# Finer-grained prefetch order on the sync queue, and a rebased count for the MLP copy semaphore

A Trainium2 kernel in raw Bass, reviewed for correctness before it was run.

## The reference

~~~python
import numpy as np
import jax
import jax.numpy as jnp
def _softmax(x, axis=-1):
    return jax.nn.softmax(x, axis=axis)
def _gelu(x):
    return jax.nn.gelu(x, approximate=True)
def _silu(x):
    return jax.nn.silu(x)
def _sigmoid(x):
    return jax.nn.sigmoid(x)
def _layernorm(x, axis=-1, eps=1e-05):
    m = jnp.mean(x, axis=axis, keepdims=True)
    v = jnp.var(x, axis=axis, keepdims=True)
    return (x - m) / jnp.sqrt(v + eps)
def _scatter_add(tgt, idx, src, axis=0):
    return tgt.at[idx].add(src)
def _segment_sum(src, seg, n):
    return jax.ops.segment_sum(src, seg, n)
kernel_name = 'mk_dlrm_tower_d1_rec_r8_f29b60'
def setup_inputs(seed: int=0):
    np.random.seed(seed)
    _w = jnp.asarray
    def _rec_inputs():
        import jax
        import jax.numpy as jnp
        _tk = jax.random.key(seed)
        ids = jnp.stack([jax.random.randint(jax.random.fold_in(_tk, 200 + f), (2048,), 0, v, jnp.int32) for f, v in enumerate([1000, 125000, 12500, 1250, 12500, 1000, 1250, 1000, 1000, 1000, 12500, 1000, 1250, 1250, 1250, 1000, 1000, 12500, 1250, 1250, 1000, 1000, 1250, 1000, 1250, 12500])], axis=1)
        tbl_0 = 0.05 * jax.random.normal(jax.random.fold_in(_tk, 500 + 0), (1000, 128), jnp.float32)
        tbl_1 = 0.05 * jax.random.normal(jax.random.fold_in(_tk, 500 + 1), (125000, 128), jnp.float32)
        tbl_2 = 0.05 * jax.random.normal(jax.random.fold_in(_tk, 500 + 2), (12500, 128), jnp.float32)
        tbl_3 = 0.05 * jax.random.normal(jax.random.fold_in(_tk, 500 + 3), (1250, 128), jnp.float32)
        tbl_4 = 0.05 * jax.random.normal(jax.random.fold_in(_tk, 500 + 4), (12500, 128), jnp.float32)
        tbl_5 = 0.05 * jax.random.normal(jax.random.fold_in(_tk, 500 + 5), (1000, 128), jnp.float32)
        tbl_6 = 0.05 * jax.random.normal(jax.random.fold_in(_tk, 500 + 6), (1250, 128), jnp.float32)
        tbl_7 = 0.05 * jax.random.normal(jax.random.fold_in(_tk, 500 + 7), (1000, 128), jnp.float32)
        tbl_8 = 0.05 * jax.random.normal(jax.random.fold_in(_tk, 500 + 8), (1000, 128), jnp.float32)
        tbl_9 = 0.05 * jax.random.normal(jax.random.fold_in(_tk, 500 + 9), (1000, 128), jnp.float32)
        tbl_10 = 0.05 * jax.random.normal(jax.random.fold_in(_tk, 500 + 10), (12500, 128), jnp.float32)
        tbl_11 = 0.05 * jax.random.normal(jax.random.fold_in(_tk, 500 + 11), (1000, 128), jnp.float32)
        tbl_12 = 0.05 * jax.random.normal(jax.random.fold_in(_tk, 500 + 12), (1250, 128), jnp.float32)
        tbl_13 = 0.05 * jax.random.normal(jax.random.fold_in(_tk, 500 + 13), (1250, 128), jnp.float32)
        tbl_14 = 0.05 * jax.random.normal(jax.random.fold_in(_tk, 500 + 14), (1250, 128), jnp.float32)
        tbl_15 = 0.05 * jax.random.normal(jax.random.fold_in(_tk, 500 + 15), (1000, 128), jnp.float32)
        tbl_16 = 0.05 * jax.random.normal(jax.random.fold_in(_tk, 500 + 16), (1000, 128), jnp.float32)
        tbl_17 = 0.05 * jax.random.normal(jax.random.fold_in(_tk, 500 + 17), (12500, 128), jnp.float32)
        tbl_18 = 0.05 * jax.random.normal(jax.random.fold_in(_tk, 500 + 18), (1250, 128), jnp.float32)
        tbl_19 = 0.05 * jax.random.normal(jax.random.fold_in(_tk, 500 + 19), (1250, 128), jnp.float32)
        tbl_20 = 0.05 * jax.random.normal(jax.random.fold_in(_tk, 500 + 20), (1000, 128), jnp.float32)
        tbl_21 = 0.05 * jax.random.normal(jax.random.fold_in(_tk, 500 + 21), (1000, 128), jnp.float32)
        tbl_22 = 0.05 * jax.random.normal(jax.random.fold_in(_tk, 500 + 22), (1250, 128), jnp.float32)
        tbl_23 = 0.05 * jax.random.normal(jax.random.fold_in(_tk, 500 + 23), (1000, 128), jnp.float32)
        tbl_24 = 0.05 * jax.random.normal(jax.random.fold_in(_tk, 500 + 24), (1250, 128), jnp.float32)
        tbl_25 = 0.05 * jax.random.normal(jax.random.fold_in(_tk, 500 + 25), (12500, 128), jnp.float32)
        _rk = jax.random.fold_in(_tk, 7)
        r_dense_features = -0.000520686 + 1.00062 * jax.random.normal(jax.random.fold_in(_rk, 101), (2048, 128), jnp.float32)
        W_top1 = 0.0405887 * jax.random.normal(jax.random.fold_in(_tk, 801), (607, 512), jnp.float32)
        W_top2 = 0.0441942 * jax.random.normal(jax.random.fold_in(_tk, 802), (512, 256), jnp.float32)
        W_top3 = 0.0625 * jax.random.normal(jax.random.fold_in(_tk, 803), (256, 1), jnp.float32)
        b_top1 = jnp.zeros((512,), jnp.float32)
        b_top2 = jnp.zeros((256,), jnp.float32)
        return (r_dense_features, ids, tbl_0, tbl_1, tbl_2, tbl_3, tbl_4, tbl_5, tbl_6, tbl_7, tbl_8, tbl_9, tbl_10, tbl_11, tbl_12, tbl_13, tbl_14, tbl_15, tbl_16, tbl_17, tbl_18, tbl_19, tbl_20, tbl_21, tbl_22, tbl_23, tbl_24, tbl_25, W_top1, b_top1, W_top2, b_top2, W_top3)
    r_dense_features, ids, tbl_0, tbl_1, tbl_2, tbl_3, tbl_4, tbl_5, tbl_6, tbl_7, tbl_8, tbl_9, tbl_10, tbl_11, tbl_12, tbl_13, tbl_14, tbl_15, tbl_16, tbl_17, tbl_18, tbl_19, tbl_20, tbl_21, tbl_22, tbl_23, tbl_24, tbl_25, W_top1, b_top1, W_top2, b_top2, W_top3 = _rec_inputs()
    def _L0_rec_setup():
        import jax, jax.numpy as jnp
        import numpy as np
        F = 26
        N = F + 1
        _TRIU_I, _TRIU_J = np.triu_indices(N, k=1)
        key = jax.random.key(seed)
        k1, k2 = jax.random.split(key)
        B, D = (2048, 128)
        dense_features = jax.random.normal(k1, (B, D), dtype=jnp.float32)
        sparse_features = jax.random.normal(k2, (B, F, D), dtype=jnp.float32)
        return {'dense_features': dense_features, 'sparse_features': sparse_features}
    _L0_rec_all = _L0_rec_setup()
    _L0_rec_in = {k: v for k, v in _L0_rec_all.items() if k in ()}
    del _L0_rec_all
    return {'r_dense_features': r_dense_features, 'ids': ids, 'tbl_0': tbl_0, 'tbl_1': tbl_1, 'tbl_2': tbl_2, 'tbl_3': tbl_3, 'tbl_4': tbl_4, 'tbl_5': tbl_5, 'tbl_6': tbl_6, 'tbl_7': tbl_7, 'tbl_8': tbl_8, 'tbl_9': tbl_9, 'tbl_10': tbl_10, 'tbl_11': tbl_11, 'tbl_12': tbl_12, 'tbl_13': tbl_13, 'tbl_14': tbl_14, 'tbl_15': tbl_15, 'tbl_16': tbl_16, 'tbl_17': tbl_17, 'tbl_18': tbl_18, 'tbl_19': tbl_19, 'tbl_20': tbl_20, 'tbl_21': tbl_21, 'tbl_22': tbl_22, 'tbl_23': tbl_23, 'tbl_24': tbl_24, 'tbl_25': tbl_25, 'W_top1': W_top1, 'b_top1': b_top1, 'W_top2': W_top2, 'b_top2': b_top2, 'W_top3': W_top3}
def reference(r_dense_features, ids, tbl_0, tbl_1, tbl_2, tbl_3, tbl_4, tbl_5, tbl_6, tbl_7, tbl_8, tbl_9, tbl_10, tbl_11, tbl_12, tbl_13, tbl_14, tbl_15, tbl_16, tbl_17, tbl_18, tbl_19, tbl_20, tbl_21, tbl_22, tbl_23, tbl_24, tbl_25, W_top1, b_top1, W_top2, b_top2, W_top3):
    import jax
    import jax.numpy as jnp
    def _L0_rec_ref(dense_features, sparse_features):
        import jax, jax.numpy as jnp
        import numpy as np
        F = 26
        N = F + 1
        _TRIU_I, _TRIU_J = np.triu_indices(N, k=1)
        combined = jnp.concatenate([dense_features[:, None, :], sparse_features], axis=1)
        interactions = jnp.einsum('bnd,bmd->bnm', combined, combined)
        interactions_flat = interactions[:, _TRIU_I, _TRIU_J]
        return jnp.concatenate([dense_features, interactions_flat], axis=1)
    e = jnp.stack([tbl_0[ids[:, 0]], tbl_1[ids[:, 1]], tbl_2[ids[:, 2]], tbl_3[ids[:, 3]], tbl_4[ids[:, 4]], tbl_5[ids[:, 5]], tbl_6[ids[:, 6]], tbl_7[ids[:, 7]], tbl_8[ids[:, 8]], tbl_9[ids[:, 9]], tbl_10[ids[:, 10]], tbl_11[ids[:, 11]], tbl_12[ids[:, 12]], tbl_13[ids[:, 13]], tbl_14[ids[:, 14]], tbl_15[ids[:, 15]], tbl_16[ids[:, 16]], tbl_17[ids[:, 17]], tbl_18[ids[:, 18]], tbl_19[ids[:, 19]], tbl_20[ids[:, 20]], tbl_21[ids[:, 21]], tbl_22[ids[:, 22]], tbl_23[ids[:, 23]], tbl_24[ids[:, 24]], tbl_25[ids[:, 25]]], axis=1)
    z = _L0_rec_ref(r_dense_features, e)
    z = z.reshape(z.shape[0], -1)
    h = jnp.concatenate([z, r_dense_features], axis=1)
    h = jnp.maximum(h @ W_top1 + b_top1, 0.0)
    h = jnp.maximum(h @ W_top2 + b_top2, 0.0)
    y = h @ W_top3
    return y
_drawn_inputs = setup_inputs
def setup_inputs(seed=0):
    import zlib
    import numpy as np
    out = dict(_drawn_inputs(seed))
    spreads = {'b_top1': (0.0, 0.1), 'b_top2': (0.0, 0.1)}
    factors = {}
    for name, (base, spread) in spreads.items():
        noise = np.random.default_rng([zlib.crc32(name.encode()), seed]).standard_normal(out[name].shape)
        drawn = base * np.exp(spread * noise) if base else spread * noise
        out[name] = jnp.asarray(drawn.astype(out[name].dtype))
    for name, factor in factors.items():
        out[name] = (out[name] * factor).astype(out[name].dtype)
    return out
~~~

## The kernel before

This version passed the check below.

~~~python
from contextlib import ExitStack
import numpy as np
import concourse.bass as bass
from concourse import mybir
F32 = mybir.dt.float32
I32 = mybir.dt.int32
ALU = mybir.AluOpType
ACT = mybir.ActivationFunctionType
P = 128
TABLES = 26
N = TABLES + 1
B = 2048
TILE_COUNT = B // P
GROUP = 256
GROUPS = B // GROUP
TILES = GROUP // P
SLOTS = 2 * TILES
HALF = N // 2
UNITS = HALF + 1
CHUNKS = -(-UNITS // 4)
H1, H2 = 512, 256
H1_CHUNKS, H2_CHUNKS = H1 // P, H2 // P
BLOCK = 4
BLOCK_COLS = BLOCK * N
TILE_BLOCKS = P // BLOCK
GROUP_BLOCKS = GROUP // BLOCK
BANK_BLOCKS = 512 // BLOCK_COLS
ROUND_BLOCKS = 2 * BANK_BLOCKS
TILE_ROUNDS = TILE_BLOCKS // ROUND_BLOCKS
ROUNDS = TILES * TILE_ROUNDS
PER_BANK = 4
TILE_BANKS = -(-N // PER_BANK)
TRANSPOSE_USES = TILES * TILE_BANKS
MLP_USES = H1_CHUNKS + H2_CHUNKS + 1
WIDE = 32
def dlrm_tower(nc, dense, ids, tables, w1_dense, w1_again, w1_units, b1, w2, b2, w3, identity, late_rows, y):
    ctx = ExitStack()
    with ctx:
        def sb(name, shape, dtype):
            return ctx.enter_context(nc.sbuf_tensor(name, shape, dtype))
        def ps(name, shape):
            return ctx.enter_context(nc.psum_tensor(name, shape, F32))
        def sem(name):
            return ctx.enter_context(nc.semaphore(name))
        identity_sb = sb("identity_sb", [P, P], F32)
        late_sb = sb("late_sb", [P, HALF], I32)
        w1d_sb = sb("w1d_sb", [P, H1], F32)
        w1a_sb = sb("w1a_sb", [P, H1], F32)
        w1u_sb = sb("w1u_sb", [P, CHUNKS, H1], F32)
        w2_sb = sb("w2_sb", [P, H1_CHUNKS, H2], F32)
        w3_sb = sb("w3_sb", [P, H2_CHUNKS], F32)
        b1_sb = sb("b1_sb", [P, H1_CHUNKS], F32)
        b2_sb = sb("b2_sb", [P, H2_CHUNKS], F32)
        ids_sb = sb("ids_sb", [P, SLOTS, TABLES], I32)
        rows = sb("rows", [P, SLOTS, N, P], F32)
        embed_t = sb("embed_t", [P, SLOTS, P, WIDE], F32)
        units = sb("units", [P, UNITS, GROUP_BLOCKS], F32)
        packed = sb("packed", [P, CHUNKS, BLOCK, GROUP_BLOCKS], F32)
        hidden1 = sb("hidden1", [P, H1_CHUNKS, GROUP], F32)
        hidden2 = sb("hidden2", [P, H2_CHUNKS, GROUP], F32)
        y_sb = sb("y_sb", [1, B], F32)
        transpose_ps = ps("transpose_ps", [P, 2, PER_BANK, P])
        gram_ps = ps("gram_ps", [P, 4, 512])
        mlp_ps = ps("mlp_ps", [P, 2, 512])
        weights_loaded = sem("weights_loaded")
        const_loaded = sem("const_loaded")
        ids_loaded = [sem(f"ids_loaded{i}") for i in range(SLOTS)]
        gathered = [sem(f"gathered{i}") for i in range(SLOTS)]
        dense_loaded = [sem(f"dense_loaded{i}") for i in range(SLOTS)]
        padding_zeroed = sem("padding_zeroed")
        w1_summed = sem("w1_summed")
        gathers_begun = sem("gathers_begun")
        rounds_begun = sem("rounds_begun")
        transposed = sem("transposed")
        embed_even = sem("embed_even")
        embed_odd = sem("embed_odd")
        gram_ready = sem("gram_ready")
        late_copied = sem("late_copied")
        early_copied = sem("early_copied")
        units_packed = sem("units_packed")
        mlp_ready = sem("mlp_ready")
        mlp_copied = sem("mlp_copied")
        y_stored = sem("y_stored")
        PACK_DMAS = 16
        GATHERS = 16 * TABLES
        def features(u):
            return range(PER_BANK * u, min(N, PER_BANK * (u + 1)))
        def gram_slot(i):
            b = 2 * (i % 2)
            return gram_ps[:, b:b + 2, 0:BANK_BLOCKS * BLOCK_COLS].rearrange("p a (q s m) -> p a q s m", s=BLOCK, m=N)
        def unit_slot(s, r, first, last):
            at = units[32 * s:32 * s + 32, first:last, r * ROUND_BLOCKS:(r + 1) * ROUND_BLOCKS]
            return at.rearrange("p k (a q) -> p a q k", a=2)
        block = ctx.enter_context(nc.Block())
        @block.sync
        def _(sp):
            def load_tile(i, slot, first):
                t = SLOTS * i + slot
                if not first:
                    sp.wait_ge(gathered[slot], GATHERS * i)
                    sp.wait_ge(transposed, TILE_BANKS * (SLOTS * (i - 1) + slot + 1))
                sp.dma_start(ids_sb[:, slot, :], ids[bass.ds(t * P, P), :]).then_inc(ids_loaded[slot], 16)
                sp.dma_start(rows[:, slot, 0, :], dense[bass.ds(t * P, P), :]).then_inc(dense_loaded[slot], 16)
            def pack(g):
                sp.wait_ge(early_copied, ROUNDS * (g + 1))
                for s in range(BLOCK):
                    for j in range(4):
                        some = len(range(j, UNITS, 4))
                        sp.dma_start(packed[32 * j:32 * j + 32, 0:some, s, :],
                                     units[32 * s:32 * s + 32, j:UNITS:4, :]).then_inc(units_packed, 16)
            for slot in range(SLOTS):
                load_tile(0, slot, True)
            sp.dma_start(identity_sb[:, :], identity).then_inc(const_loaded, 16)
            sp.dma_start(late_sb[:, :], late_rows).then_inc(const_loaded, 16)
            sp.dma_start(w1d_sb[:, :], w1_dense).then_inc(weights_loaded, 16)
            sp.dma_start(w1a_sb[:, :], w1_again).then_inc(weights_loaded, 16)
            sp.dma_start(w1u_sb[:, 0:CHUNKS - 1, :],
                         w1_units[0:(CHUNKS - 1) * P, :].rearrange("(c p) h -> p c h", p=P)).then_inc(weights_loaded, 16)
            sp.dma_start(w1u_sb[0:64, CHUNKS - 1, :], w1_units[(CHUNKS - 1) * P:, :]).then_inc(weights_loaded, 16)
            sp.dma_start(b1_sb[:, :], b1).then_inc(weights_loaded, 16)
            sp.dma_start(w2_sb[:, :, :], w2.rearrange("(c p) h -> p c h", p=P)).then_inc(weights_loaded, 16)
            sp.dma_start(b2_sb[:, :], b2).then_inc(weights_loaded, 16)
            sp.dma_start(w3_sb[:, :], w3).then_inc(weights_loaded, 16)
            pack(0)
            pack(1)
            with sp.Fori(1, GROUPS // 2) as i:
                for slot in range(SLOTS):
                    load_tile(i, slot, False)
                pack(2 * i)
                pack(2 * i + 1)
            sp.wait_ge(mlp_copied, MLP_USES * GROUPS)
            sp.dma_start(y.rearrange("(a b) c -> a (b c)", a=1), y_sb[0:1, :]).then_inc(y_stored, 16)
            sp.wait_ge(y_stored, 16)
        @block.gpsimd
        def _(pool):
            def gather(i, slot):
                pool.wait_ge(ids_loaded[slot], 16 * (i + 1))
                pool.sem_inc(gathers_begun, 1)
                for f in range(TABLES):
                    nc.gpsimd.indirect_dma_start(
                        rows[:, slot, 1 + f, :], None, tables[f],
                        bass.IndirectOffsetOnAxis(ids_sb[:, slot, f:f + 1], 0)).then_inc(gathered[slot], 16)
            with pool.Fori(0, TILE_COUNT // SLOTS) as i:
                for slot in range(SLOTS):
                    gather(i, slot)
        def copy_transposes(copy, t2, u, buf):
            f = features(u)
            bank = (t2 * TILE_BANKS + u) % 2
            out = embed_t[:, buf * TILES + t2, :, f[0]:f[-1] + 1].rearrange("p b n -> p n b")
            return copy(out, transpose_ps[:, bank, 0:len(f), :])
        @block.scalar
        def _(act):
            def embed_copies(g, buf):
                for v in range(TRANSPOSE_USES // 2):
                    use = 2 * v
                    act.wait_ge(transposed, TRANSPOSE_USES * g + use + 1)
                    copy_transposes(nc.scalar.copy, use // TILE_BANKS, use % TILE_BANKS, buf).then_inc(embed_even, 1)
            def mlp_copies(g):
                for m in range(MLP_USES):
                    act.wait_ge(mlp_ready, MLP_USES * g + m + 1)
                    src = mlp_ps[:, m % 2, 0:GROUP]
                    if m < H1_CHUNKS:
                        nc.scalar.activation(hidden1[:, m, :], src, ACT.Relu, bias=b1_sb[:, m:m + 1]).then_inc(mlp_copied, 1)
                    elif m < H1_CHUNKS + H2_CHUNKS:
                        c = m - H1_CHUNKS
                        nc.scalar.activation(hidden2[:, c, :], src, ACT.Relu, bias=b2_sb[:, c:c + 1]).then_inc(mlp_copied, 1)
                    else:
                        out = y_sb[0:1, bass.ds(g * GROUP, GROUP)].rearrange("p (q s) -> p s q", s=BLOCK)
                        nc.scalar.copy(out, src[0:1, :].rearrange("p (s q) -> p s q", s=BLOCK)).then_inc(mlp_copied, 1)
            def late_columns(g):
                for r in range(ROUNDS):
                    act.wait_ge(gram_ready, ROUNDS * g + r + 1)
                    for s in range(BLOCK):
                        last = nc.scalar.copy(unit_slot(s, r, 0, UNITS),
                                              gram_slot(r)[32 * s:32 * s + 32, :, :, s, HALF:N])
                    last.then_inc(late_copied, 1)
            act.wait_ge(weights_loaded, 16 * 8)
            embed_copies(0, 0)
            late_columns(0)
            with act.Fori(0, GROUPS // 2 - 1) as i:
                for half in range(2):
                    g = 2 * i + 1 + half
                    embed_copies(g, 1 - half)
                    mlp_copies(g - 1)
                    late_columns(g)
            embed_copies(GROUPS - 1, 1)
            mlp_copies(GROUPS - 2)
            late_columns(GROUPS - 1)
            mlp_copies(GROUPS - 1)
        @block.vector
        def _(dve):
            def embed_copies(g, buf):
                for v in range(TRANSPOSE_USES // 2):
                    use = 2 * v + 1
                    dve.wait_ge(transposed, TRANSPOSE_USES * g + use + 1)
                    copy_transposes(nc.vector.tensor_copy, use // TILE_BANKS, use % TILE_BANKS, buf).then_inc(embed_odd, 1)
            def early_columns(g):
                for r in range(ROUNDS):
                    dve.wait_ge(late_copied, ROUNDS * g + r + 1)
                    dve.sem_inc(rounds_begun, 1)
                    for s in range(BLOCK):
                        rows_taken = late_sb[32 * s:32 * s + 32, None, None, :].to_broadcast([32, 2, BANK_BLOCKS, HALF])
                        last = nc.vector.copy_predicated(unit_slot(s, r, 1, UNITS), rows_taken,
                                                         gram_slot(r)[32 * s:32 * s + 32, :, :, s, 0:HALF])
                    last.then_inc(early_copied, 1)
            dve.wait_ge(const_loaded, 32)
            for slot in range(SLOTS):
                last = nc.vector.memset(embed_t[:, slot, :, N:WIDE], 0.0)
            last.then_inc(padding_zeroed, 1)
            embed_copies(0, 0)
            dve.wait_ge(weights_loaded, 16 * 8)
            nc.vector.tensor_tensor(w1d_sb[:, :], w1d_sb[:, :], w1a_sb[:, :], ALU.add).then_inc(w1_summed, 1)
            early_columns(0)
            with dve.Fori(0, GROUPS // 2 - 1) as i:
                for half in range(2):
                    g = 2 * i + 1 + half
                    embed_copies(g, 1 - half)
                    early_columns(g)
            embed_copies(GROUPS - 1, 1)
            early_columns(GROUPS - 1)
        @block.tensor
        def _(pe):
            def transposes(pair, buf, first):
                g = 2 * pair + buf
                for t2 in range(TILES):
                    slot = buf * TILES + t2
                    pe.wait_ge(dense_loaded[slot], 16 * (pair + 1))
                    pe.wait_ge(gathered[slot], GATHERS * (pair + 1))
                    for u in range(TILE_BANKS):
                        use = t2 * TILE_BANKS + u
                        if not (first and use < 2):
                            pe.wait_ge((embed_even, embed_odd)[use % 2], TRANSPOSE_USES // 2 * g + use // 2)
                        for i, f in enumerate(features(u)):
                            last = nc.tensor.transpose(transpose_ps[:, use % 2, i, :], rows[:, slot, f, :], identity_sb[:, :])
                        last.then_inc(transposed, 1)
            def grams(g, buf, first):
                for r in range(ROUNDS):
                    if r % TILE_ROUNDS == 0:
                        done = (r // TILE_ROUNDS + 1) * TILE_BANKS
                        pe.wait_ge(embed_even, TRANSPOSE_USES // 2 * g + (done + 1) // 2)
                        pe.wait_ge(embed_odd, TRANSPOSE_USES // 2 * g + done // 2)
                    if not (first and r < 2):
                        pe.wait_ge(early_copied, ROUNDS * g + r - 1)
                    slot = buf * TILES + r // TILE_ROUNDS
                    for i in range(ROUND_BLOCKS):
                        b = (r % TILE_ROUNDS) * ROUND_BLOCKS + i
                        at = (i % BANK_BLOCKS) * BLOCK_COLS
                        last = nc.tensor.matmul(gram_ps[:, 2 * (r % 2) + i // BANK_BLOCKS, at:at + BLOCK_COLS],
                                                embed_t[:, slot, b * BLOCK:(b + 1) * BLOCK, :],
                                                embed_t[:, slot, b * BLOCK:(b + 1) * BLOCK, 0:N],
                                                start=True, stop=True)
                    last.then_inc(gram_ready, 1)
            def dense_columns(buf):
                whole = embed_t[:, buf * TILES:(buf + 1) * TILES, :, 0]
                return whole.rearrange("p t (q s) -> p s t q", s=BLOCK)
            def mlp(g, buf, first):
                pe.wait_ge(units_packed, 16 * PACK_DMAS * (g + 1))
                for m in range(MLP_USES):
                    out = mlp_ps[:, m % 2, 0:GROUP]
                    if not (first and m < 2):
                        need = {H1_CHUNKS: H1_CHUNKS, H1_CHUNKS + H2_CHUNKS: H1_CHUNKS + H2_CHUNKS}.get(m, m - 1 if m else 0)
                        pe.wait_ge(mlp_copied, MLP_USES * g + need)
                    if m < H1_CHUNKS:
                        h = slice(m * P, (m + 1) * P)
                        for c in range(CHUNKS):
                            k = P if c < CHUNKS - 1 else 64
                            nc.tensor.matmul(out, w1u_sb[0:k, c, h], packed[0:k, c, :, :], start=(c == 0), stop=False)
                        last = nc.tensor.matmul(out, w1d_sb[:, h], dense_columns(buf), start=False, stop=True)
                    elif m < H1_CHUNKS + H2_CHUNKS:
                        h = slice((m - H1_CHUNKS) * P, (m - H1_CHUNKS + 1) * P)
                        for c in range(H1_CHUNKS):
                            last = nc.tensor.matmul(out, w2_sb[:, c, h], hidden1[:, c, :], start=(c == 0), stop=(c == H1_CHUNKS - 1))
                    else:
                        for c in range(H2_CHUNKS):
                            last = nc.tensor.matmul(out[0:1, :], w3_sb[:, c:c + 1], hidden2[:, c, :],
                                                    start=(c == 0), stop=(c == H2_CHUNKS - 1))
                    last.then_inc(mlp_ready, 1)
            pe.wait_ge(const_loaded, 32)
            transposes(0, 0, True)
            pe.wait_ge(padding_zeroed, 1)
            grams(0, 0, True)
            pe.wait_ge(w1_summed, 1)
            pe.wait_ge(weights_loaded, 16 * 8)
            with pe.Fori(0, GROUPS // 2 - 1) as i:
                for half in range(2):
                    g, buf = 2 * i + 1 + half, 1 - half
                    transposes(i + half, buf, False)
                    mlp(g - 1, 1 - buf, False)
                    grams(g, buf, False)
            transposes(GROUPS // 2 - 1, 1, False)
            mlp(GROUPS - 2, 0, False)
            grams(GROUPS - 1, 1, False)
            mlp(GROUPS - 1, 1, False)
def unit_rows():
    def pair(i, j):
        i, j = min(i, j), max(i, j)
        return P + i * N - i * (i + 1) // 2 + (j - i - 1)
    seen, rows = set(), -np.ones((UNITS, 32), int)
    for k in range(UNITS):
        for n in range(N):
            m = k - 1 if k and k <= n < k + HALF else HALF + k
            if n != m and pair(n, m) not in seen:
                seen.add(pair(n, m))
                rows[k, n] = pair(n, m)
    assert len(seen) == N * (N - 1) // 2
    return rows.reshape(-1)
def by_partition(x):
    return np.ascontiguousarray(x.reshape(-1, P).T)
def kernel(**inputs):
    import concourse.bacc as bacc
    from concourse.bass_utils import run_bass_kernel_spmd
    a = {name: np.asarray(x) for name, x in inputs.items()}
    pairs = P + N * (N - 1) // 2
    w1 = a["W_top1"]
    where = unit_rows()
    w1_units = np.zeros((UNITS * 32, H1), w1.dtype)
    w1_units[where >= 0] = w1[where[where >= 0]]
    late = np.zeros((BLOCK, 32, HALF), np.int32)
    for k in range(1, UNITS):
        late[:, k:k + HALF, k - 1] = 1
    given = {
        "dense": a["r_dense_features"], "ids": a["ids"],
        **{f"table{f}": a[f"tbl_{f}"] for f in range(TABLES)},
        "w1_dense": np.ascontiguousarray(w1[0:P]), "w1_again": np.ascontiguousarray(w1[pairs:]), "w1_units": w1_units,
        "b1": by_partition(a["b_top1"]), "w2": a["W_top2"], "b2": by_partition(a["b_top2"]), "w3": by_partition(a["W_top3"]),
        "identity": np.eye(P, dtype=np.float32), "late_rows": late.reshape(P, HALF),
    }
    nc = bacc.Bacc("TRN2", target_bir_lowering=False, num_devices=1)
    aps = {n: nc.dram_tensor(n, x.shape, mybir.dt.from_np(x.dtype), kind="ExternalInput").ap() for n, x in given.items()}
    y = nc.dram_tensor("y", (B, 1), F32, kind="ExternalOutput").ap()
    tables = [aps.pop(f"table{f}") for f in range(TABLES)]
    dlrm_tower(nc, tables=tables, y=y, **aps)
    result = run_bass_kernel_spmd(nc, [given], core_ids=[0])
    return result.results[0]["y"]
~~~

## The change

The sync engine used to pack two groups before it reloaded any of the four input slots, so the next gathers started late. The new loop reloads the two slots of one half as soon as their transposes are done, then packs that half's group, so that the gathers for the next pair overlap the Gram and MLP work. The scalar engine also gives `mlp_copied` one increment at the start, and every wait on it is raised by one. `mlp` also drops its `first` argument, and no wait on the semaphore has a target of zero.

~~~diff
--- before.py
+++ after.py
@@ -120,16 +120,16 @@
             sp.dma_start(b1_sb[:, :], b1).then_inc(weights_loaded, 16)
             sp.dma_start(w2_sb[:, :, :], w2.rearrange("(c p) h -> p c h", p=P)).then_inc(weights_loaded, 16)
             sp.dma_start(b2_sb[:, :], b2).then_inc(weights_loaded, 16)
             sp.dma_start(w3_sb[:, :], w3).then_inc(weights_loaded, 16)
-            pack(0)
-            pack(1)
-            with sp.Fori(1, GROUPS // 2) as i:
-                for slot in range(SLOTS):
-                    load_tile(i, slot, False)
-                pack(2 * i)
-                pack(2 * i + 1)
-            sp.wait_ge(mlp_copied, MLP_USES * GROUPS)
+            with sp.Fori(0, GROUPS // 2 - 1) as i:
+                for half in range(2):
+                    for slot in range(half * TILES, (half + 1) * TILES):
+                        load_tile(i + 1, slot, False)
+                    pack(2 * i + half)
+            pack(GROUPS - 2)
+            pack(GROUPS - 1)
+            sp.wait_ge(mlp_copied, MLP_USES * GROUPS + 1)
             sp.dma_start(y.rearrange("(a b) c -> a (b c)", a=1), y_sb[0:1, :]).then_inc(y_stored, 16)
             sp.wait_ge(y_stored, 16)
         @block.gpsimd
         def _(pool):
@@ -173,8 +173,9 @@
                     for s in range(BLOCK):
                         last = nc.scalar.copy(unit_slot(s, r, 0, UNITS),
                                               gram_slot(r)[32 * s:32 * s + 32, :, :, s, HALF:N])
                     last.then_inc(late_copied, 1)
+            act.sem_inc(mlp_copied, 1)
             act.wait_ge(weights_loaded, 16 * 8)
             embed_copies(0, 0)
             late_columns(0)
             with act.Fori(0, GROUPS // 2 - 1) as i:
@@ -252,15 +253,14 @@
                     last.then_inc(gram_ready, 1)
             def dense_columns(buf):
                 whole = embed_t[:, buf * TILES:(buf + 1) * TILES, :, 0]
                 return whole.rearrange("p t (q s) -> p s t q", s=BLOCK)
-            def mlp(g, buf, first):
+            def mlp(g, buf):
                 pe.wait_ge(units_packed, 16 * PACK_DMAS * (g + 1))
                 for m in range(MLP_USES):
                     out = mlp_ps[:, m % 2, 0:GROUP]
-                    if not (first and m < 2):
-                        need = {H1_CHUNKS: H1_CHUNKS, H1_CHUNKS + H2_CHUNKS: H1_CHUNKS + H2_CHUNKS}.get(m, m - 1 if m else 0)
-                        pe.wait_ge(mlp_copied, MLP_USES * g + need)
+                    need = {H1_CHUNKS: H1_CHUNKS, H1_CHUNKS + H2_CHUNKS: H1_CHUNKS + H2_CHUNKS}.get(m, max(m - 1, 0))
+                    pe.wait_ge(mlp_copied, MLP_USES * g + need + 1)
                     if m < H1_CHUNKS:
                         h = slice(m * P, (m + 1) * P)
                         for c in range(CHUNKS):
                             k = P if c < CHUNKS - 1 else 64
@@ -284,14 +284,14 @@
             with pe.Fori(0, GROUPS // 2 - 1) as i:
                 for half in range(2):
                     g, buf = 2 * i + 1 + half, 1 - half
                     transposes(i + half, buf, False)
-                    mlp(g - 1, 1 - buf, False)
+                    mlp(g - 1, 1 - buf)
                     grams(g, buf, False)
             transposes(GROUPS // 2 - 1, 1, False)
-            mlp(GROUPS - 2, 0, False)
+            mlp(GROUPS - 2, 0)
             grams(GROUPS - 1, 1, False)
-            mlp(GROUPS - 1, 1, False)
+            mlp(GROUPS - 1, 1)
 def unit_rows():
     def pair(i, j):
         i, j = min(i, j), max(i, j)
         return P + i * N - i * (i + 1) // 2 + (j - i - 1)
~~~

## The check

The check is the build for the chip, then a run in the instruction-level simulator with its race detector on. The run must end, and the outputs must be finite and agree with the reference within bounds. The ways it can end:

A. it passes
B. a data race: two accesses to the same memory (SBUF, PSUM or DRAM) that nothing orders, a PSUM bank conflict among them
C. a semaphore race: a wait that different increments can meet, or an increment or clear that is not ordered with a wait and can change what the wait sees
D. deadlock or hang: instructions wait on each other for ever, whether the build finds the cycle, the simulator stops, or the run times out
E. NaN or inf turns up in an output or on the way
F. wrong values: finite, but they differ from the reference by more than the check allows
G. a read of memory that was never written or still holds another tile's data, or an access out of bounds
H. the build refuses the kernel: no space, an operand or instruction that the hardware rules do not allow, or a check of the builder such as low-precision accumulation
I. the chip stops the program with an error

## The review, before the run

**Coverage of the sync stream.** `sp.Fori(0, GROUPS // 2 - 1)` makes trips i = 0, 1, 2. They issue loads (1; slots 0,1), pack 0, loads (1; 2,3), pack 1, and so on to loads (3; 2,3), pack 5. Packs 6 and 7 follow. Rounds 1 to 3 are loaded for all slots and packs 0 to 7 each run once. The largest row offset is (4·3+3)·128 = 1920, so the slice ends at 2048.

**Deadlock, the largest risk of a reordering.**
- Loads (1; 0,1) wait for `transposed` ≥ 7 and 14. `transposes(0, 0, True)` supplies these using only the initial loads.
- Pack 0 waits for `early_copied` ≥ 8, from `grams(0)`.
- Loads (1; 2,3) wait for 21 and 28, from group 1's transposes. PE runs those before `mlp(0)`, and they need no later sync work.
- Pack 1 waits for 16. It needs `grams(1)`, which follows `mlp(0)`, which needs pack 0, already issued.
- Loads (2; 0) wait for `gathered[0]` ≥ 832 and `transposed` ≥ 35. Both rest on loads (1; 0), issued earlier.
- The pattern repeats. Group 6 needs loads (3; 0,1) and group 7 needs loads (3; 2,3), all issued before packs 6 and 7. The pool visits slots 0 to 3 in the same order. No cycle appears.

**Input slots refilled earlier.** The old order held refills behind pack 1, so the guards now matter more.
- `ids_sb[:, slot]` is read by the gathers, and `gathered[slot]` ≥ 416·i covers all 26 of them.
- `rows[:, slot]` is read by the transposes. Tile 4(i−1)+slot ends at count 7·(4(i−1)+slot+1), exactly the awaited value.
- New gathers wait for `ids_loaded[slot]`, whose DMA follows that wait, so they are ordered after the old reads.
- The next round's increments of `gathered`, `dense_loaded` and `ids_loaded` for a slot follow the earlier round's waits through the same chain.

**`units` and `packed`.** `late_columns(g+1)` overwrites `units` only after `gram_ready` from `grams(g+1)`. PE issues that after `mlp(g)`, which waited for `units_packed` ≥ 256(g+1), so pack g has finished reading. Pack g+1 waits for `early_copied` ≥ 8(g+2), which implies `mlp(g)` has finished reading `packed`. The sync reorder does not weaken either chain.

**`embed_t`.** The PE order is unchanged: `transposes(g)` follows `mlp(g-2)` and `grams(g-2)`, the last readers of that buffer.

**`mlp_copied` counts.** ACT adds 1 + 7·8 = 57, and sync waits for 57. PE waits for 7g+1 plus 0, 0, 1, 2, 4, 4, 6.
- For m = 2 and 3, the copy out of the same `mlp_ps` bank is counted.
- For m = 4, all four `hidden1` chunks are counted, and for m = 6 both `hidden2` chunks are.
- For the next group's m = 0 and 1, all seven earlier copies are counted.
- The last PE target is 49+6+1 = 56, which is reachable.
- No waiter was left on the old base, and all three `mlp` callers lost the argument.

**Least trusted place.** `act.sem_inc(mlp_copied, 1)` is a sequencer increment on a semaphore otherwise raised by ACT engine completions. The Trainium skill's PSUM page warns that a sequencer increment does not signal completion of earlier engine work. Here it is the first ACT instruction and stands for no data. Every activation is issued after it in the same stream, so the increments have one order and no target can be met early. The sync block also raises semaphores without any start-up handshake, through its first DMAs.

**Build.** `i + 1` inside `bass.ds` and wait values is the same kind of expression as PE's `2 * i + 1 + half`. `sem_inc` is already used on two other engines. The change adds no tiles, semaphores or operand shapes.

**Values, NaN and uninitialised reads.** No arithmetic or layout changes. The unwritten upper half of the last `packed` chunk is still skipped by k = 64.

Chances: A 91%, B 2%, C 3%, D 2%, E 0.3%, F 0.5%, G 0.4%, H 0.6%, I 0.2%.

Forecast: A.

## The result

The version passed the check.

## Which parts matter

Each of these was run through the same check:

- the change without its part at lines 124 to 131 (from `pack(0)`) of the kernel before: read memory that it had not written, or went out of bounds ("RuntimeError: Attempt to read data for sbuf tensor y_sb (id: 22) accessed memory that's partially uninitialized")
- the change without its part at lines 177 to 177 (from `act.wait_ge(weights_loaded, 16 * 8)`) of the kernel before: deadlocked ("DeadlockException: Deadlock detected! / simulate(): machine quiescent with 41 timeline(s) still parked — deadlock: /   core 0 I-1092: parked on SemWait { wait: SyncWait { sync_type: semaphore, id: 122, ant_name: Some("late_copied"), wait_mode: sem_ge_reg, wait_value: None, wait_reg: Some("DVE_tmp_1089") }, receive_overhead_ns: 11 }")

## Why

**The rebased count.** `act.sem_inc(mlp_copied, 1)` is the first ACT instruction, and every MLP copy comes after it in the same stream. The total is therefore 1 + 7·8 = 57. PE waits for `MLP_USES * g + need + 1`, which is 7g+1 plus 0, 0, 1, 2, 4, 4, 6. Each target still stands for the same number of finished copies as before the change. The last PE target is 49 + 6 + 1 = 56.

Both partial runs show that the increment and the waits belong together:

- **Without the sync part.** The old final line waits for `MLP_USES * GROUPS`, which is 56. The first count carries no data, so 56 means 55 copies. The missing copy is group 7, m = 6, which writes columns 1792 to 2047 of `y_sb`. The DMA to `y` can then start early. The tool reported a read of `y_sb` that was "partially uninitialized". With `+ 1`, the wait can be met only after that copy.
- **Without the increment.** In PE order, `transposes` of group 1 comes first, then `mlp(0)`, whose first wait on `mlp_copied` needs ≥ 1. In ACT order, `embed_copies(1, 1)` comes first, then `mlp_copies(0)`, which waits for `mlp_ready` ≥ 1, then `late_columns(1)`. PE waits for ACT's first count, and ACT waits for a matmul behind PE's wait. DVE is a bystander. Its `early_columns(1)` first needs `late_copied` ≥ 9, which ACT would raise only in `late_columns(1)`. The message shows a DVE wait on `late_copied` with a register value, as a wait inside the loop would have. The value itself is not printed.

**The new sync order.** Trips i = 0, 1, 2 reload two slots for round i+1 and then pack one group, twice per trip.

- The first reloads wait for `transposed` ≥ 7 and 14 (group 0), then 21 and 28 (group 1). PE issues group 1's transposes before `mlp(0)`, and they need only the initial loads.
- Pack 1 needs `grams(1)`, which comes after `mlp(0)`, which needs pack 0. Pack 0 is earlier in the sync stream.
- Later trips repeat this. Group 2 needs the reloads of slots 0 and 1 issued ahead of pack 0.
- A reload of slots 0 and 1 placed behind `pack(2 * i + 2)` would close a cycle, because that pack needs the group those slots feed (not run).

**Slots refilled earlier.** `load_tile(i + 1, slot, False)` waits for `gathered[slot]` ≥ 416(i+1), so all 26 gathers have finished with `ids_sb`. It also waits for `transposed` to reach the slot's own previous tile, so `rows` is free. New gathers wait for `ids_loaded[slot]`, whose DMA follows both waits. Passing `i` in place of `i + 1` would reload the wrong tile under the wrong guards (not run).

**`units` and `packed`.** `late_columns(g+1)` waits for `gram_ready` from `grams(g+1)`. PE issues that after `mlp(g)`, which waited for 256(g+1) on `units_packed`. Pack g+1 waits for `early_copied` ≥ 8(g+2), so `mlp(g)` has finished reading `packed`. This uses the program-order completion of matmuls that the Trainium skill's TensorE page on matmul and the clock gate states. Only one pack is in flight at a time, so the shared semaphore cannot be filled by a later pack.

**Not settled.** The first partial run removed the reordering and the final `+ 1` together. No run isolates the new order, and nothing shown measures whether it saves time.

## On a chip

All the runs shown are simulator runs, so whether the earlier reloads shorten the kernel on a chip is open. The DMA guards wait for full counts, which by the Trainium skill's DMA page are the only values that mean all data has landed; no chip run is shown.

## The review in hindsight

The forecast was right. The deciding step was the count: "ACT adds 1 + 7·8 = 57, and sync waits for 57", with "No waiter was left on the old base". The two partial runs fail where that count says they must: a final wait left at 56 lets the `y` DMA go one copy early, and a missing first increment stops PE at `mlp(0)`.

The deadlock trace also held: it traced the first trip's `transposed` and `early_copied` waits and two waits of the second trip back to work already issued, and took the later trips as a repeat. Naming the new increment as the least trusted place was apt: it is necessary, and the review closed it by noting that it stands for no data and precedes every activation in its stream.

The statement that `mlp(g)` has finished reading `packed` uses in-order completion of matmuls without saying so. The conclusion is unaffected.

## What to carry to other kernels

When a semaphore's base count is shifted, list every waiter on every engine and work out the last target against the new total. When the base is raised by one, a waiter left on the old base can be released one event early, as the read of `y_sb` showed, and a base increment left out can stop the first waiter for ever. In the deadlock, the printed wait was on a bystander, so trace back through the engine that should have raised that semaphore until two waits face each other.
